# A change to a kernel

A Trainium2 kernel in Tile. Each change is traced through the code before it is run; then its result is given, and at the end why.

## The inputs

From the reference program:

~~~python
kernel_name = 'mk_flamingo_gated_d2_seqx_r8_79eb75'
~~~

The reference program's inputs, by name, type and shape:

~~~text
x: float32 [16, 128, 256]
ctx_2048: float32 [16, 128, 256]
g_xattn: float32 [2]
g_ffn: float32 [2]
L0_xattn_ssm_kernel: float32 [16, 256]
L0_xattn_D: float32 [16]
L0_ffn_w12: float32 [8, 256, 256]
L0_ffn_w3: float32 [8, 256, 128]
L0_ffn_router_w: float32 [8, 256]
L0_ffn_expert_bias: float32 [8]
L0_ffn_sw1: float32 [1024, 256]
L0_ffn_sw2: float32 [1024, 256]
L0_ffn_sw3: float32 [256, 1024]
L1_ffn_Wr: float32 [32, 256]
L1_ffn_br: float32 [32]
L1_ffn_W1: float32 [32, 128, 256]
L1_ffn_W2: float32 [32, 256, 128]
L1_ffn_Ws1: float32 [256, 256]
L1_ffn_Ws2: float32 [256, 256]
~~~

## The kernel

This version passes the check below. Parts that the changes do not touch are left out, as marked.

~~~python
from contextlib import ExitStack
import numpy as np
import concourse.bass as bass
import concourse.tile as tile
from concourse import mybir
from concourse._compat import with_exitstack
from concourse.masks import make_causal_mask, make_identity
F32 = mybir.dt.float32
I32 = mybir.dt.int32
BF16 = mybir.dt.bfloat16
U32 = mybir.dt.uint32
AF = mybir.ActivationFunctionType
ALU = mybir.AluOpType
AX = mybir.AxisListType
P = 128
B = 16
D = 256
KC = D // P
EPS = 1e-5
BIG = 3.0e38
CH = 4
NCHUNK = B // CH
TOK = CH * P
SSM_H, SSM_I = 16, 8
HALF = B // 2
E0, SH0 = 8, 8
E1, SH1, TOPK1, G1 = 32, 2, 6, 8
NT1 = B * TOPK1 + E1 - 1
ROW = D + 2 * TOPK1
GROUPS = [(0, 4), (4, 8), (8, 12), (12, 14), (14, 15), (15, 16)]
GRP = 4
W1_ROW = KC * P + D
W1_END = E1 * W1_ROW
NH, HD = 16, 16
@with_exitstack
def flamingo(ctx: ExitStack, tc: tile.TileContext, a: dict, out: bass.AP):
    nc = tc.nc
    V, S, G, T = nc.vector, nc.scalar, nc.gpsimd, nc.tensor
    base = ctx.enter_context(tc.tile_pool(name="base", bufs=1))
    wpool = ctx.enter_context(tc.tile_pool(name="weights", bufs=1))
    small = ctx.enter_context(tc.tile_pool(name="small", bufs=2))
    dram = ctx.enter_context(tc.tile_pool(name="dram", bufs=1, space=bass.MemoryType.DRAM))
    psum = ctx.enter_context(tc.tile_pool(name="psum", bufs=2, space=bass.MemoryType.PSUM))
    def bank(tag, name, bufs):
        return psum.tile([P, 512], F32, tag=tag, name=name, bufs=bufs)
    xs = [base.tile([P, D], F32, tag=f"x{b}", name=f"x{b}") for b in range(B)]
    def row(name, n):
        t = base.tile([P, n], F32, tag=name, name=name)
        nc.scalar.dma_start(out=t, in_=bass.AP(tensor=a[name].tensor, offset=0, ap=[[0, P], [1, n]]))
        return t
    tg_x, tg_f = row("g_xattn", 2), row("g_ffn", 2)
    d_row = row("L0_xattn_D", SSM_H)
    bias0 = row("L0_ffn_expert_bias", E0)
    br1 = row("L1_ffn_br", E1)
    rw0 = base.tile([P, KC, E0], F32, tag="rw0", name="rw0")
    nc.scalar.dma_start(out=rw0, in_=a["rw0"])
    rw1 = base.tile([P, KC, E1], F32, tag="rw1", name="rw1")
    nc.scalar.dma_start(out=rw1, in_=a["rw1"])
    ws = base.tile([P, SH1, W1_ROW], F32, tag="ws", name="ws")
    ident = base.tile([P, P], F32, tag="ident", name="ident")
    make_identity(nc, ident)
    causal = base.tile([P, P], F32, tag="causal", name="causal")
    make_causal_mask(nc, causal, mask_val=BIG)
    causal_b = base.tile([P, P], BF16, tag="causal_b", name="causal_b")
    V.tensor_copy(causal_b, causal)
    ident_b = base.tile([P, P], BF16, tag="ident_b", name="ident_b")
    V.tensor_copy(ident_b, ident)
    io_i = base.tile([P, E1], I32, tag="io_i", name="io_i")
    G.iota(io_i, pattern=[[1, E1]], base=0, channel_multiplier=0)
    io_f = base.tile([P, E1], F32, tag="io_f", name="io_f")
    V.tensor_copy(io_f, io_i)
    before_me = base.tile([P, P], BF16, tag="before_me", name="before_me")
    V.memset(before_me, 1.0)
    G.affine_select(
        out=before_me, in_=before_me, pattern=[[1, P]], compare_op=ALU.is_gt, fill=0.0, base=0, channel_multiplier=-1
    )
    ones_b = base.tile([P, P], BF16, tag="ones_b", name="ones_b")
    V.memset(ones_b, 1.0)
    cum = [base.tile([P, E1], BF16, tag="cum0", name="cum_start")]
    V.memset(cum[0], 0.0)
    pi = base.tile([P, 1], I32, tag="pi", name="pi")
    G.iota(pi, pattern=[[0, 1]], base=0, channel_multiplier=1)
    pf = base.tile([P, 1], F32, tag="pf", name="pf")
    V.tensor_copy(pf, pi)
    V.tensor_scalar_mul(pf, pf, float(P))
    aside_i = base.tile([P, NT1], I32, tag="aside_i", name="aside_i")
    G.iota(aside_i, pattern=[[P, NT1]], base=0, channel_multiplier=1)
    aside = base.tile([P, NT1], F32, tag="aside", name="aside")
    V.tensor_copy(aside, aside_i)
    places_i = base.tile([P, B, TOPK1], I32, tag="places_i", name="places_i")
    G.iota(places_i, pattern=[[P * TOPK1, B], [1, TOPK1]], base=NT1 * P, channel_multiplier=TOPK1)
    places = base.tile([P, B, TOPK1], F32, tag="places", name="places")
    V.tensor_copy(places, places_i)
    gates = base.tile([P, B, TOPK1], F32, tag="gates", name="gates")
    zrow = base.tile([P, E1], F32, tag="zrow", name="zrow")
    V.memset(zrow, 0.0)
    sent = dram.tile([NT1 * P, ROW], F32, tag="sent", name="sent")
    parts = dram.tile([(NT1 + B * TOPK1) * P, D], F32, tag="parts", name="parts")
    zero = base.tile([P, ROW], F32, tag="zero", name="zero")
    G.memset(zero, 0.0)
    keys = [base.tile([P, KC, 2, P], F32, tag=f"keys{i}", name=f"keys{i}") for i in range(3)]
    for k in keys:
        G.memset(k, 0.0)
    vals = [base.tile([P, NH, 32], F32, tag=f"vals{i}", name=f"vals{i}") for i in range(2)]
# ... lines 105 to 109 left out
    tg_h = base.tile([P, 1], F32, tag="tg_h", name="tg_h")
    V.tensor_scalar_mul(tg_h, tg_f[:, 0:1], 0.5)
    state = {}
    for name, n in [("full", E1), ("shift", E1), ("used", 1)]:
        state[name] = base.tile([P, n], F32, tag=f"{name}0", name=f"{name}_start")
        V.memset(state[name], 0.0)
    owners = base.tile([P, len(GROUPS)], F32, tag="owners", name="owners")
    def norm_T(pool, tiles, dst, label, keep=None, scale=1.0):
        n = len(tiles)
        st = small.tile([P, n, 6], F32, tag="st", name=f"st_{label}", bufs=3)
        mv = small.tile([P, n, 2], F32, tag="mv", name=f"mv_{label}", bufs=3)
        rs = small.tile([P, n], F32, tag="rs", name=f"rs_{label}", bufs=3)
        for i, b in enumerate(tiles):
            V.bn_stats(out=st[:, i, :], in_=xs[b])
            V.bn_aggr(out=mv[:, i, :], in_=st[:, i, :])
        V.tensor_scalar_add(rs, mv[:, :, 1], EPS)
        S.activation(rs, rs, AF.Sqrt)
        V.reciprocal(rs, rs)
        for i in range(0, n, 2):
            tp = bank("tr", f"tp_{label}_{i}", 2)
            m = min(2, n - i)
            for k in range(m):
                if keep is None:
                    xn = pool.tile([P, D], F32, tag="xn", name=f"xn_{label}_{i + k}", bufs=3)
                else:
                    xn = keep(i + k)
                V.tensor_scalar(
                    xn, xs[tiles[i + k]], mv[:, i + k, 0:1], rs[:, i + k : i + k + 1], ALU.subtract, ALU.mult
                )
                for kc in range(KC):
                    at = (k * KC + kc) * P
                    T.transpose(tp[:, at : at + P], xn[:, kc * P : (kc + 1) * P], ident)
            src = tp[:, : m * D].rearrange("p (k c t) -> p k c t", k=m, c=KC)
            S.activation(dst(i // 2), src, AF.Copy, scale=scale)
    with tc.tile_pool(name="conv", bufs=2) as cv:
        toe = [cv.tile([P, 4, D], F32, tag=f"toe{i}", name=f"toe{i}", bufs=1) for i in range(SSM_H // 4)]
        cT = [cv.tile([P, KC, HALF, P], F32, tag=f"cT{i}", name=f"cT{i}", bufs=1) for i in range(2)]
        def load_half(i):
            for b in range(i * HALF, (i + 1) * HALF):
                nc.sync.dma_start(out=xs[b], in_=a["x"][b])
            for kc in range(KC):
                nc.sync.dma_start(out=cT[i][:, kc], in_=a["ctxT"][kc, :, i * HALF : (i + 1) * HALF, :])
        load_half(0)
        han = []
        for i in range(SSM_H // 2):
            u = cv.tile([P, 2, D], F32, tag="han", name=f"han{i}")
            nc.sync.dma_start(
                out=u,
                in_=bass.AP(tensor=a["ssm_rev"].tensor, offset=i * 2 * (P + D), ap=[[1, P], [P + D, 2], [1, D]]),
            )
            han.append(u)
        load_half(1)
        wts = wpool.tile([P, W1_END], F32, tag="w", name="wts0")
        wB = wts[:, : KC * 2 * SH0 * P].rearrange("p (c k n) -> p c k n", c=KC, k=2)
        nc.sync.dma_start(out=wB[:, :, 0], in_=a["sw1"])
        nc.sync.dma_start(out=wB[:, :, 1], in_=a["sw2"])
        at = KC * 2 * SH0 * P
        wC = wts[:, at : at + (SH0 + E0) * D].rearrange("p (b n) -> p b n", n=D)
        at += (SH0 + E0) * D
        nc.sync.dma_start(out=wC[:, :SH0], in_=a["sw3"])
        nc.sync.dma_start(out=wC[:, SH0:], in_=a["w3"])
        wA = wts[:, at : at + KC * E0 * D].rearrange("p (c e n) -> p c e n", c=KC, e=E0)
        nc.sync.dma_start(out=wA, in_=a["w12"])
        for kc in range(KC):
            nc.sync.dma_start(out=ws[:, :, kc * P : (kc + 1) * P], in_=a["Ws1"][:, kc])
        nc.sync.dma_start(out=ws[:, :, KC * P :], in_=a["Ws2"])
        nc.sync.dma_start(
            out=sent.rearrange("(p n) d -> p n d", n=NT1), in_=zero.unsqueeze(1).to_broadcast([P, NT1, ROW])
        )
        eye2 = cv.tile([P, D], F32, tag="eye2", name="eye2", bufs=1)
        V.memset(eye2, 0.0)
        V.tensor_copy(eye2[:, :P], ident)
        for h in range(SSM_H):
            V.scalar_tensor_tensor(
                toe[h // 4][:, h % 4, :], eye2, d_row[:, h : h + 1], han[h // 2][:, h % 2, ::-1], ALU.mult, ALU.add
            )
        def prepare(i):
            qT = cv.tile([P, KC, HALF, P], F32, tag="qT", name=f"qT{i}")
            norm_T(
                cv,
                list(range(i * HALF, (i + 1) * HALF)),
                lambda j: qT[:, :, 2 * j : 2 * j + 2, :].rearrange("p c k t -> p k c t"),
                f"conv{i}",
            )
            return qT
        def convolve(i, qT):
            oT = cv.tile([P, KC, HALF, P], F32, tag="oT", name=f"oT{i}")
            n = HALF * SSM_I
            for h in range(SSM_H):
                hs = slice(h * SSM_I, (h + 1) * SSM_I)
                kv = cv.tile([P, KC, HALF, SSM_I, SSM_I], F32, tag="kv", name=f"kv{i}_{h}", bufs=2)
                full = [P, HALF, SSM_I, SSM_I]
# ... lines 202 to 207 left out
                for lb in range(KC):
# ... lines 209 to 218 left out
                    pr = cv.tile([P, n, SSM_I], F32, tag="pr", name=f"pr{i}_{h}_{lb}", bufs=2)
# ... lines 220 to 237 left out
    work = ctx.enter_context(tc.tile_pool(name="work", bufs=2))
    BIGS = 5
    def chunk_T(c, label, scale=1.0):
        xT = work.tile([P, KC, TOK], F32, tag="xT", name=f"xT_{label}{c}", bufs=4)
        norm_T(
            work,
            list(range(c * CH, (c + 1) * CH)),
            lambda j: xT[:, :, 2 * j * P : 2 * (j + 1) * P].rearrange("p c (k t) -> p k c t", k=2),
            f"{label}{c}",
            scale=scale,
        )
        return xT
    def router(xT, n, rw, ne, label):
        lg = bank("tr", f"lg_{label}", 2)
        for t in range(n):
            for kc in range(KC):
                T.matmul(
                    lg[:, t * ne : (t + 1) * ne],
                    lhsT=xT[:, kc, t * P : (t + 1) * P],
                    rhs=rw[:, kc, :],
                    start=(kc == 0),
                    stop=(kc == KC - 1),
                )
        return lg[:, : n * ne].rearrange("p (t e) -> p t e", t=n)
    def top_mask(score, nt, n, k, label, full=False):
        m8 = small.tile([P, nt, 8], F32, tag="m8", name=f"m8_{label}")
        i8 = small.tile([P, nt, 8], U32, tag="i8", name=f"i8_{label}")
        for t in range(nt):
            V.max(m8[:, t, :], score[:, t, :])
            V.max_index(i8[:, t, :], m8[:, t, :], score[:, t, :])
        f8 = small.tile([P, nt, 8], F32, tag="f8", name=f"f8_{label}")
        V.tensor_copy(f8, i8)
        eq = small.tile([P, nt, k, n], F32, tag=f"eq{n}_{k}", name=f"eq_{label}", bufs=1)
        mask = small.tile([P, nt, n], F32, tag=f"mask{n}", name=f"mask_{label}")
        V.tensor_tensor(
            eq,
            io_f[:, :n].unsqueeze(1).unsqueeze(1).to_broadcast([P, nt, k, n]),
            f8[:, :, :k].unsqueeze(3).to_broadcast([P, nt, k, n]),
            ALU.is_equal,
        )
        V.tensor_reduce(mask, eq.rearrange("p t k n -> p t n k"), AX.X, ALU.add)
        return (m8, f8, eq, mask) if full else mask
    def silu_gate(a_ps, b_ps, out, n, label):
        s = work.tile([P, TOK], F32, tag="act", name=f"silu_{label}", bufs=4)[:, :n]
        S.activation(s, a_ps, AF.Tanh, scale=0.5)
        V.scalar_tensor_tensor(s, s, 1.0, a_ps, ALU.add, ALU.mult)
        V.tensor_tensor(out, s, b_ps, ALU.mult)
    def sigmoid(lg, add, shape, label):
        s = small.tile(shape, F32, tag=f"s{shape[2]}", name=f"s_{label}")
        if add is not None:
            V.tensor_tensor(s, lg, add, ALU.add)
            lg = s
        S.activation(s, lg, AF.Exp, scale=-1.0)
        V.tensor_scalar_add(s, s, 1.0)
        V.reciprocal(s, s)
        return s
    def route0(xT, c):
        shape = [P, CH, E0]
        s = sigmoid(router(xT, CH, rw0, E0, f"r0_{c}"), None, shape, f"r0_{c}")
        sel = small.tile(shape, F32, tag="sel0", name=f"sel0_{c}")
        V.tensor_tensor(sel, s, bias0.unsqueeze(1).to_broadcast(shape), ALU.add)
        mask = top_mask(sel, CH, E0, 2, f"e0_{c}")
        w = small.tile(shape, F32, tag="w0", name=f"w_r0_{c}")
        V.tensor_tensor(w, s, mask, ALU.mult)
        den = small.tile([P, CH], F32, tag="den", name=f"den_r0_{c}", bufs=3)
# ... lines 303 to 306 left out
        gate = small.tile(shape, F32, tag="gate0", name=f"gate_r0_{c}", bufs=2)
        V.tensor_tensor(gate, w, den.unsqueeze(2).to_broadcast(shape), ALU.mult)
        return gate
    def choose1(xT, g):
        b0, b1 = GROUPS[g]
        n = b1 - b0
        shape = [P, n, E1]
        lg = router(xT, n, rw1, E1, f"r1_{g}")
        s = sigmoid(lg, br1.unsqueeze(1).to_broadcast(shape), shape, f"r1_{g}")
        v = s.rearrange("p t (g q) -> p (t g) q", q=4)
        hi = small.tile([P, n * G1, 2], F32, tag="hi", name=f"hi_{g}")
        lo = small.tile([P, n * G1, 2], F32, tag="lo", name=f"lo_{g}")
        V.tensor_tensor(hi, v[:, :, 0:2], v[:, :, 2:4], ALU.max)
        V.tensor_tensor(lo, v[:, :, 0:2], v[:, :, 2:4], ALU.min)
        m1 = small.tile([P, n * G1], F32, tag="m1", name=f"m1_{g}")
        m2 = small.tile([P, n * G1], F32, tag="m2", name=f"m2_{g}")
        m3 = small.tile([P, n * G1], F32, tag="m3", name=f"m3_{g}")
        V.tensor_tensor(m1, hi[:, :, 0], hi[:, :, 1], ALU.max)
        V.tensor_tensor(m2, hi[:, :, 0], hi[:, :, 1], ALU.min)
        V.tensor_tensor(m3, lo[:, :, 0], lo[:, :, 1], ALU.max)
        V.tensor_tensor(m2, m2, m3, ALU.max)
        gw = small.tile([P, n, G1], F32, tag="gw", name=f"gw_{g}")
        V.tensor_tensor(gw.rearrange("p t g -> p (t g)"), m1, m2, ALU.add)
        gmask = top_mask(gw, n, G1, 4, f"g1_{g}")
        ms = small.tile(shape, F32, tag="ms", name=f"ms_{g}")
        V.tensor_tensor(
            ms.rearrange("p t (g q) -> p (t g) q", q=4),
            v,
            gmask.rearrange("p t g -> p (t g)").unsqueeze(2).to_broadcast([P, n * G1, 4]),
            ALU.mult,
        )
        m8, f8, eq, mask = top_mask(ms, n, E1, TOPK1, f"e1_{g}", full=True)
        den = small.tile([P, n], F32, tag="den", name=f"den_r1_{g}", bufs=3)
        V.tensor_reduce(den, m8[:, :, :TOPK1], AX.X, ALU.add)
        V.tensor_scalar_add(den, den, 1e-20)
        V.reciprocal(den, den)
        V.tensor_scalar(den, den, 2.5, tg_f[:, 1:2], ALU.mult, ALU.mult)
        V.tensor_tensor(
            gates[:, b0:b1, :], m8[:, :, :TOPK1], den.unsqueeze(2).to_broadcast([P, n, TOPK1]), ALU.mult
        )
        return f8, eq, mask
    def place1(g, f8, eq, mask):
        b0, b1 = GROUPS[g]
        n = b1 - b0
        shape = [P, n, E1]
        mb = small.tile(shape, BF16, tag="mb", name=f"mb_{g}", bufs=2)
        V.tensor_copy(mb, mask)
        ps = bank("tr", f"pos_{g}", 2)
        for t in range(n):
            nxt = base.tile([P, E1], BF16, tag=f"cum{(b0 + t + 1) % 8}", name=f"cum{b0 + t + 1}")
            at = slice(t * E1, (t + 1) * E1)
            T.matmul(ps[:, at], lhsT=before_me, rhs=mb[:, t, :], start=True, stop=False)
            T.matmul(ps[:, at], lhsT=ones_b, rhs=cum[-1], start=False, stop=True)
            V.tensor_tensor(nxt, cum[-1], mb[:, t, :], ALU.add)
            cum.append(nxt)
        T.matmul(ps[:, n * E1 : (n + 1) * E1], lhsT=ones_b, rhs=cum[-1], start=True, stop=True)
        def new(name, n=E1):
            return base.tile([P, n], F32, tag=f"{name}{(g + 1) % 3}", name=f"{name}_{g}")
        up_i = small.tile([P, E1], I32, tag="up_i", name=f"up_i_{g}")
        V.tensor_scalar_add(up_i, ps[:, n * E1 : (n + 1) * E1], float(P - 1))
        V.tensor_single_scalar(up_i, up_i, -P, op=ALU.bitwise_and)
        full = new("full")
        V.tensor_copy(full, up_i)
        more = small.tile([P, E1], F32, tag="more", name=f"more_{g}")
        V.tensor_tensor(more, full, state["full"], ALU.subtract)
        end = small.tile([P, E1], F32, tag="end", name=f"end_{g}")
        V.tensor_tensor_scan(end, more, zrow, 0.0, ALU.add, ALU.add)
        V.tensor_scalar(end, end, state["used"], None, ALU.add)
        used = new("used", 1)
        V.tensor_copy(used, end[:, E1 - 1 : E1])
        over = small.tile([P, E1], F32, tag="over", name=f"over_{g}")
        V.tensor_scalar(over, end, pf, None, ALU.is_le)
        V.tensor_reduce(owners[:, g : g + 1], over, AX.X, ALU.add)
        jump = small.tile([P, E1], F32, tag="jump", name=f"jump_{g}")
        V.tensor_tensor(jump, end, full, ALU.subtract)
        diff = small.tile([P, E1], F32, tag="diff", name=f"diff_{g}")
        V.tensor_tensor(diff, jump, state["shift"], ALU.subtract)
        slot = small.tile(shape, F32, tag="slot", name=f"slot_{g}", bufs=2)
        rank = ps[:, : n * E1].rearrange("p (t e) -> p t e", t=n)
        V.tensor_tensor(slot, rank, state["full"].unsqueeze(1).to_broadcast(shape), ALU.is_lt)
        V.tensor_tensor(slot, slot, diff.unsqueeze(1).to_broadcast(shape), ALU.mult)
        V.tensor_tensor(slot, rank, slot, ALU.subtract)
        V.tensor_tensor(slot, slot, jump.unsqueeze(1).to_broadcast(shape), ALU.add)
        shift = new("shift")
        V.scalar_tensor_tensor(shift, more, 0.0, diff, ALU.is_gt, ALU.mult)
        V.tensor_tensor(shift, shift, state["shift"], ALU.add)
        state.update(full=full, used=used, shift=shift)
        V.tensor_tensor(eq, eq, slot.unsqueeze(2).to_broadcast([P, n, TOPK1, E1]), ALU.mult)
        dst_f = small.tile([P, n, TOPK1], F32, tag="dst_f", name=f"dstf_{g}", bufs=2)
        V.tensor_reduce(dst_f, eq, AX.X, ALU.add)
        dst = small.tile([P, n, TOPK1], U32, tag="dst", name=f"dst_{g}", bufs=2)
        V.tensor_copy(dst, dst_f)
        return f8, dst
    def up(w, xT, n, name):
        ps = bank("mm", name, 2)[:, :n]
        for kc in range(KC):
            T.matmul(ps, lhsT=w(kc), rhs=xT[:, kc, :n], start=(kc == 0), stop=(kc == KC - 1))
        return ps
    def down(hids, ws, gate, tiles, label):
        o = bank("o", f"o_{label}", 2)
        for k, (t, _) in enumerate(tiles):
            for j, (h, w) in enumerate(zip(hids, ws)):
                T.matmul(
                    o[:, k * D : (k + 1) * D],
                    lhsT=h[:, t * P : (t + 1) * P],
                    rhs=w,
                    start=(j == 0),
                    stop=(j == len(hids) - 1),
                )
        for k, (t, b) in enumerate(tiles):
            V.scalar_tensor_tensor(xs[b], o[:, k * D : (k + 1) * D], gate(t), xs[b], ALU.mult, ALU.add)
    def pairs(b0, b1):
        return [[(b - b0, b) for b in range(i, min(i + 2, b1))] for i in range(b0, b1, 2)]
    def glu(w1, w2, xT, h, label):
        p1 = up(w1, xT, TOK, f"pg_{label}")
        p2 = up(w2, xT, TOK, f"pu_{label}")
        silu_gate(p1, p2, h, TOK, label)
    def ffn0(c, xT, gate):
        shared, steps = [], []
        tiles = pairs(c * CH, (c + 1) * CH)
        def hidden(j):
            if j % 4 == 0:
                big = work.tile([P, 4, TOK], F32, tag="big", name=f"hs{c}_{j}", bufs=BIGS)
                shared.extend(big[:, i, :] for i in range(4))
            cols = slice(j * P, (j + 1) * P)
            glu(lambda kc: wB[:, kc, 0, cols], lambda kc: wB[:, kc, 1, cols], xT, shared[j], f"s{c}_{j}")
        def routed(e, h):
            glu(lambda kc: wA[:, kc, e, :P], lambda kc: wA[:, kc, e, P:], xT, h, f"e{c}_{e}")
# ... lines 435 to 441 left out
        def expert(e):
            hs[e] = work.tile([P, TOK], F32, tag="h", name=f"he{c}_{e}", bufs=3)
            routed(e, hs[e])
        def back(e):
            for i, ts in enumerate(tiles):
                down([hs[e]], [wC[:, SH0 + e, :]], lambda t: gate[:, t, e : e + 1], ts, f"e{c}_{e}_{i}")
# ... lines 448 to 455 left out
    def attend(b, xT):
        kz, v = keys[b % 3], vals[b % 2]
        got = {}
        def load():
            for m in range(2):
                for r in range(4):
                    at = slice(32 * r + HD * m, 32 * r + HD * (m + 1))
                    nc.sync.dma_start(out=kz[at, :, m, :], in_=a["ctxT"][:, at, b, :].rearrange("c p t -> p c t"))
            nc.sync.dma_start(out=v[:, :, :HD], in_=a["ctx"][b].rearrange("t (h d) -> t h d", d=HD))
            got["ex"] = work.tile([P, NH, P], F32, tag="big", name=f"ex{b}", bufs=BIGS)
            got["mn"] = small.tile([P, NH], F32, tag="mx", name=f"mn{b}", bufs=3)
# ... lines 467 to 498 left out
        def turn():
            got["pT"] = pT = work.tile([P, NH, P], F32, tag="big", name=f"pT{b}", bufs=BIGS)
            for r in range(4):
                tp = bank("tr", f"pt{b}_{r}", 2)
                for i in range(4):
                    T.transpose(tp[:, i * P : (i + 1) * P], got["ex"][:, 4 * r + i, :], ident)
                dst = pT[:, 4 * r : 4 * r + 4, :].rearrange("p h t -> p (h t)")
                (S.copy if r == 3 else V.tensor_copy)(dst, tp)
        def values():
# ... lines 508 to 519 left out
            got["oS"] = oS = work.tile([P, NH // 4, P], F32, tag="act", name=f"oS{b}", bufs=4)
            S.copy(oS.rearrange("p j t -> p (j t)"), oT)
        def add():
            o = bank("o", f"av{b}", 2)
            for j in range(NH // 4):
                T.transpose(o[:, j * P : (j + 1) * P], got["oS"][:, j, :], ident)
            o = o.rearrange("p (h d) -> p h d", d=32)
            rd = small.tile([P, NH], F32, tag="rd", name=f"rd{b}", bufs=3)
            V.reciprocal(rd, o[:, :, HD])
            av = work.tile([P, NH, HD], F32, tag="av", name=f"avs{b}")
            V.scalar_tensor_tensor(
                av, o[:, :, :HD], tg_x[:, 1:2], rd.unsqueeze(2).to_broadcast([P, NH, HD]), ALU.mult, ALU.mult
            )
            V.tensor_tensor(xs[b], xs[b], av.rearrange("p h d -> p (h d)"), ALU.add)
        return [lambda: scores(0), lambda: scores(1), turn, values, add]
    def shared1(xT, g):
        b0, b1 = GROUPS[g]
        n = (b1 - b0) * P
        hs = []
        for j in range(SH1):
            ps = up(lambda kc: ws[:, j, kc * P : (kc + 1) * P], xT, n, f"p1_{g}_{j}")
            r = work.tile([P, TOK], F32, tag="act", name=f"relu_{g}_{j}", bufs=4)[:, :n]
            S.activation(r, ps, AF.Relu)
            h = work.tile([P, TOK], F32, tag="h", name=f"h1_{g}_{j}", bufs=3)[:, :n]
            S.activation(h, r, AF.Square)
            hs.append(h)
        for i, ts in enumerate(pairs(b0, b1)):
            down(hs, [ws[:, j, KC * P :] for j in range(SH1)], lambda t: tg_f[:, 1:2], ts, f"sh{g}_{i}")
    scatters = []
    def after(ins, others, reason):
        for other in others:
            tc.add_manual_dep(
                ins.ins,
                other.ins.name,
                mybir.DependencyInfo(mybir.DependencyClass.Sync, mybir.DependencyReason.DATA),
                reason=reason,
            )
    def dispatch(g):
        b0, b1 = GROUPS[g]
        n = b1 - b0
        got = {}
        def norm():
            got["rows"] = rows = [
                work.tile([P, ROW], F32, tag="row", name=f"row{b}", bufs=6) for b in range(b0, b1)
            ]
            got["xT"] = xT = work.tile([P, KC, TOK], F32, tag="xT", name=f"xT1_{g}", bufs=4)
            norm_T(
                work,
                list(range(b0, b1)),
                lambda j: xT[:, :, 2 * j * P : min(2 * j + 2, n) * P].rearrange("p c (k t) -> p k c t", t=P),
                f"f1{g}",
                keep=lambda k: rows[k][:, :D],
            )
        def choose():
            got["chosen"] = choose1(got["xT"], g)
        def send():
            rows = got["rows"]
            expert, dst = place1(g, *got["chosen"])
            for t in range(n):
                V.tensor_scalar_add(rows[t][:, D : D + TOPK1], expert[:, t, :TOPK1], 1.0)
                V.tensor_copy(rows[t][:, D + TOPK1 :], places[:, b0 + t, :])
                for k in range(TOPK1):
                    ins = G.indirect_dma_start(
                        out=sent[:, :],
                        out_offset=bass.IndirectOffsetOnAxis(ap=dst[:, t, k : k + 1], axis=0),
                        in_=rows[t],
                        in_offset=None,
                    )
                    for other in scatters:
                        tc.declare_no_dep(ins.ins, other.ins, reason="no two of the rows sent share a place")
                    scatters.append(ins)
        return [norm, choose, send], lambda: shared1(got["xT"], g)
    def attention(c):
        aT = []
        steps = [lambda: aT.append(chunk_T(c, "at", -(HD**-0.5)))]
        parts = {}
        def part(b, i):
            if b not in parts:
                parts[b] = attend(b, aT[0])
            parts[b][i]()
        b0 = c * CH
        late = []
        for b in range(b0, b0 + CH + 1):
            for now, before in [(0, None), (None, 2), (1, None), (None, 3), (None, 4)]:
                if now is not None and b < b0 + CH:
                    steps.append(lambda b=b, i=now: part(b, i))
                if before is not None and b > b0:
                    steps.append(lambda b=b, i=before: part(b - 1, i))
# ... lines 608 to 613 left out
    def woven(*lists):
        at = [((i + 0.5) / len(l), k, step) for k, l in enumerate(lists) for i, step in enumerate(l)]
        for _, _, step in sorted(at, key=lambda x: x[:2]):
            step()
    def first(c):
        xT = chunk_T(c, "f0")
        return ffn0(c, xT, route0(xT, c))
    woven(first(0))
    late = []
    for c in range(NCHUNK):
        steps, then = attention(c)
        if c + 1 < NCHUNK:
            woven(first(c + 1), steps + late)
        else:
            woven(steps, late)
        late = then
    for step in late:
        step()
    w1 = wpool.tile([P, W1_END], F32, tag="w", name="wts1")
    by_expert = w1.rearrange("p (e n) -> p e n", n=W1_ROW)
    for e0 in range(0, E1, E1 // 4):
        e1 = e0 + E1 // 4
        for kc in range(KC):
            nc.scalar.dma_start(out=by_expert[:, e0:e1, kc * P : (kc + 1) * P], in_=a["W1"][:, kc, e0:e1, :])
        nc.scalar.dma_start(out=by_expert[:, e0:e1, KC * P :], in_=a["W2"][:, e0:e1, :])
    own = base.tile([P, 1], F32, tag="own", name="own")
    V.tensor_reduce(own, owners, AX.X, ALU.add)
    own_i = base.tile([P, 1], I32, tag="own_i", name="own_i")
    V.tensor_copy(own_i, own)
    V.tensor_single_scalar(own_i, own_i, E1 - 1, op=ALU.bitwise_and)
    V.tensor_copy(own, own_i)
    ps = bank("tr", "table", 2)
    T.matmul(ps[:, :P], lhsT=own.to_broadcast([P, P]), rhs=ident, start=True, stop=True)
    owner = base.tile([P, P], F32, tag="owner", name="owner")
    V.tensor_scalar_add(owner, ps[:, :P], 1.0)
    table = base.tile([P, P], I32, tag="table", name="table")
    V.tensor_scalar(table, ps[:, :P], float(W1_ROW), None, ALU.mult)
    results, summed = [], []
    chunk = 0
    def last_tile(c):
        return NT1 - (NCHUNK - 1 - c) * CH * TOPK1
    def combine(c):
        n = P * TOPK1
        for b in range(c * CH, (c + 1) * CH):
            for k0 in range(0, TOPK1, 2):
                part = work.tile([P, 2, D], F32, tag="act", name=f"part{b}_{k0}", bufs=4)
                at = NT1 * P + b * n
                src = parts[at : at + n, :].rearrange("(p k) d -> p k d", k=TOPK1)
                load = nc.sync.dma_start(out=part, in_=src[:, k0 : k0 + 2])
                for ins in results[last_tile(c) :]:
                    tc.declare_no_dep(load.ins, ins.ins, reason="later tiles have no row of a chunk that is summed")
                after(load, results[: last_tile(c)], "a chunk's results come from any of the first tiles")
                summed.append(load)
                for k in range(2):
                    V.scalar_tensor_tensor(
                        xs[b], part[:, k, :], gates[:, b, k0 + k : k0 + k + 1], xs[b], ALU.mult, ALU.add
                    )
            nc.sync.dma_start(out=out[b], in_=xs[b])
    for t in range(NT1):
        if t % GRP == 0:
            n = min(GRP, NT1 - t)
            offsets = nc.values_load_multi_w_load_instructions(
                table[0:1, t : t + n],
                engines=[mybir.EngineType.Activation],
                min_val=0,
                max_val=(E1 - 1) * W1_ROW,
                skip_runtime_bounds_check_because="the table holds numbers of experts times their weights' size",
            )[1]
            rows = work.tile([P, GRP, ROW], F32, tag="big", name=f"got{t}", bufs=BIGS)[:, :n]
            load = nc.sync.dma_start(out=rows, in_=sent[t * P : (t + n) * P, :].rearrange("(g p) d -> p g d", p=P))
            after(load, scatters, "a tile's rows come from any batch")
            mine = small.tile([P, GRP, TOPK1], F32, tag="mine", name=f"mine{t}", bufs=3)[:, :n]
            V.tensor_tensor(
                mine,
                rows[:, :, D : D + TOPK1],
                owner[:, t : t + n].unsqueeze(2).to_broadcast([P, n, TOPK1]),
                ALU.is_equal,
            )
            V.tensor_tensor(mine, mine, rows[:, :, D + TOPK1 :], ALU.mult)
            to_f = small.tile([P, GRP], F32, tag="to_f", name=f"to_f{t}", bufs=3)[:, :n]
            V.tensor_reduce(to_f, mine, AX.X, ALU.add)
            to = small.tile([P, GRP], U32, tag="to", name=f"to{t}", bufs=4)[:, :n]
            V.tensor_tensor(to, to_f, aside[:, t : t + n], ALU.max)
        if t % 2 == 0:
            pair = range(t, min(t + 2, NT1))
            m = len(pair)
            tp = bank("tr", f"xt{t}", 2)
            eh = bank("mm", f"eh{t}", 2)
            eo = bank("o", f"eo{t}", 2)
            wt = work.tile([P, 2, W1_ROW], F32, tag="xT", name=f"wt{t}", bufs=4)
            for i, u in enumerate(pair):
                S.copy(wt[:, i], w1[:, bass.ds(offsets[u % GRP], W1_ROW)])
                for kc in range(KC):
                    at = i * D + kc * P
                    T.transpose(tp[:, at : at + P], rows[:, u % GRP, kc * P : (kc + 1) * P], ident)
            xt = work.tile([P, 2 * D], F32, tag="h", name=f"xts{t}", bufs=3)
            V.tensor_copy(xt[:, : m * D], tp[:, : m * D])
            for i in range(m):
                for kc in range(KC):
                    cols = slice(kc * P, (kc + 1) * P)
                    T.matmul(
                        eh[:, i * P : (i + 1) * P],
                        lhsT=wt[:, i, cols],
                        rhs=xt[:, i * D + kc * P : i * D + (kc + 1) * P],
                        start=(kc == 0),
                        stop=(kc == KC - 1),
                    )
            r = work.tile([P, ROW], F32, tag="row", name=f"er{t}", bufs=6)[:, : m * P]
            S.activation(r, eh[:, : m * P], AF.Relu)
            h = work.tile([P, D], F32, tag="xn", name=f"ehs{t}", bufs=3)[:, : m * P]
            V.tensor_tensor(h, r, eh[:, : m * P], ALU.mult)
            for i in range(m):
                T.matmul(
                    eo[:, i * D : (i + 1) * D],
                    lhsT=h[:, i * P : (i + 1) * P],
                    rhs=wt[:, i, KC * P :],
                    start=True,
                    stop=True,
                )
            y = work.tile([P, 2, D], F32, tag="ey", name=f"ey{t}", bufs=3)
            S.copy(y[:, :m, :].rearrange("p i d -> p (i d)"), eo[:, : m * D])
        ins = G.indirect_dma_start(
            out=parts[:, :],
            out_offset=bass.IndirectOffsetOnAxis(ap=to[:, t % GRP : t % GRP + 1], axis=0),
            in_=y[:, t % 2, :],
            in_offset=None,
        )
        for other in results:
            tc.declare_no_dep(ins.ins, other.ins, reason="no two results share a place")
        for load in summed:
            tc.declare_no_dep(ins.ins, load.ins, reason="later tiles have no row of a chunk that is summed")
        results.append(ins)
        if t + 1 == min(NT1, last_tile(chunk) + 6):
            combine(chunk)
            chunk += 1
def _rows(w):
    w = np.moveaxis(w, -1, 0)
    return np.moveaxis(w.reshape(KC, P, *w.shape[1:]), 0, 1)
def _layout(i):
    blocks = lambda w: np.moveaxis(w.T.reshape(-1, P, w.shape[0]), 0, 1)
    pad = np.zeros((SSM_H, P), np.float32)
    return {
        "x": i["x"],
        "ctx": i["ctx_2048"],
        "ctxT": i["ctx_2048"].transpose(2, 0, 1).reshape(KC, P, B, P),
        "g_xattn": i["g_xattn"],
        "g_ffn": i["g_ffn"],
        "ssm_rev": np.concatenate([i["L0_xattn_ssm_kernel"][:, ::-1], pad], axis=1),
        "L0_xattn_D": i["L0_xattn_D"],
        "L0_ffn_expert_bias": i["L0_ffn_expert_bias"],
# ... lines 764 to 776 left out
def kernel(**inputs):
# ... lines 778 to 782 left out
    for name, v in laid.items():
        v = np.ascontiguousarray(v)
        arrays[f"in_{name}"] = v
        args[name] = nc.dram_tensor(f"in_{name}", v.shape, mybir.dt.from_np(v.dtype), kind="ExternalInput").ap()
    out = nc.dram_tensor("out_0", (B, P, D), F32, kind="ExternalOutput").ap()
# ... lines 788 to 792 left out
~~~

## The check

Each version is built for the chip and then run in the instruction-level simulator with its race detector on. The run must end, and the outputs must be finite and agree with the reference within bounds. A version can fail by a data race, a semaphore race, a deadlock, NaN or inf, wrong values, a read of memory that it has not written, or a refusal by the build. The simulator fills memory that was never written with NaN and refuses most reads of bytes that still belong to an earlier tile. Tile gives a tile its slot at its first write; tiles of one tag take their slots in the order in which the code first writes them, while other ready work may be reordered; a deadlock over slots is found when the kernel is built. The race detector takes semaphore waits and drains, with what follows from them, as order. Queue order serves between TensorE's matmuls and transposes, except in the row-tile case below; on another engine it does not order a compute instruction's write after an earlier compute instruction's read, whatever the distance. It also counts as data races, when nothing orders them, two engines on one PSUM bank and 32-partition quadrant, reads included; two matmuls from different row tiles of one tiling mode into one bank and quadrant; and two Pool instructions in which different Q7 cores both read or both write the same 16 partitions, the cores being counted from each operand's start partition. A wait on an engine's compute instruction covers its earlier compute instructions. Most reads of SBUF or PSUM bytes last written under another tensor's name are refused, padding included.

## Change 1, to the kernel above

~~~diff
--- before.py
+++ after.py
@@ -26,7 +26,6 @@
 E0, SH0 = 8, 8
 E1, SH1, TOPK1, G1 = 32, 2, 6, 8
 NT1 = B * TOPK1 + E1 - 1
-ROW = D + 2 * TOPK1
 GROUPS = [(0, 4), (4, 8), (8, 12), (12, 14), (14, 15), (15, 16)]
 GRP = 4
 W1_ROW = KC * P + D
@@ -83,20 +82,13 @@
     pf = base.tile([P, 1], F32, tag="pf", name="pf")
     V.tensor_copy(pf, pi)
     V.tensor_scalar_mul(pf, pf, float(P))
-    aside_i = base.tile([P, NT1], I32, tag="aside_i", name="aside_i")
-    G.iota(aside_i, pattern=[[P, NT1]], base=0, channel_multiplier=1)
-    aside = base.tile([P, NT1], F32, tag="aside", name="aside")
-    V.tensor_copy(aside, aside_i)
-    places_i = base.tile([P, B, TOPK1], I32, tag="places_i", name="places_i")
-    G.iota(places_i, pattern=[[P * TOPK1, B], [1, TOPK1]], base=NT1 * P, channel_multiplier=TOPK1)
-    places = base.tile([P, B, TOPK1], F32, tag="places", name="places")
-    V.tensor_copy(places, places_i)
+    places = base.tile([P, B, TOPK1], U32, tag="places", name="places")
     gates = base.tile([P, B, TOPK1], F32, tag="gates", name="gates")
     zrow = base.tile([P, E1], F32, tag="zrow", name="zrow")
     V.memset(zrow, 0.0)
-    sent = dram.tile([NT1 * P, ROW], F32, tag="sent", name="sent")
-    parts = dram.tile([(NT1 + B * TOPK1) * P, D], F32, tag="parts", name="parts")
-    zero = base.tile([P, ROW], F32, tag="zero", name="zero")
+    sent = dram.tile([NT1 * P, D], F32, tag="sent", name="sent")
+    parts = dram.tile([NT1 * P, D], F32, tag="parts", name="parts")
+    zero = base.tile([P, D], F32, tag="zero", name="zero")
     G.memset(zero, 0.0)
     keys = [base.tile([P, KC, 2, P], F32, tag=f"keys{i}", name=f"keys{i}") for i in range(3)]
     for k in keys:
@@ -174,7 +166,7 @@
             nc.sync.dma_start(out=ws[:, :, kc * P : (kc + 1) * P], in_=a["Ws1"][:, kc])
         nc.sync.dma_start(out=ws[:, :, KC * P :], in_=a["Ws2"])
         nc.sync.dma_start(
-            out=sent.rearrange("(p n) d -> p n d", n=NT1), in_=zero.unsqueeze(1).to_broadcast([P, NT1, ROW])
+            out=sent.rearrange("(p n) d -> p n d", n=NT1), in_=zero.unsqueeze(1).to_broadcast([P, NT1, D])
         )
         eye2 = cv.tile([P, D], F32, tag="eye2", name="eye2", bufs=1)
         V.memset(eye2, 0.0)
@@ -276,7 +268,7 @@
             ALU.is_equal,
         )
         V.tensor_reduce(mask, eq.rearrange("p t k n -> p t n k"), AX.X, ALU.add)
-        return (m8, f8, eq, mask) if full else mask
+        return (m8, eq, mask) if full else mask
     def silu_gate(a_ps, b_ps, out, n, label):
         s = work.tile([P, TOK], F32, tag="act", name=f"silu_{label}", bufs=4)[:, :n]
         S.activation(s, a_ps, AF.Tanh, scale=0.5)
@@ -335,7 +327,7 @@
             gmask.rearrange("p t g -> p (t g)").unsqueeze(2).to_broadcast([P, n * G1, 4]),
             ALU.mult,
         )
-        m8, f8, eq, mask = top_mask(ms, n, E1, TOPK1, f"e1_{g}", full=True)
+        m8, eq, mask = top_mask(ms, n, E1, TOPK1, f"e1_{g}", full=True)
         den = small.tile([P, n], F32, tag="den", name=f"den_r1_{g}", bufs=3)
         V.tensor_reduce(den, m8[:, :, :TOPK1], AX.X, ALU.add)
         V.tensor_scalar_add(den, den, 1e-20)
@@ -344,8 +336,8 @@
         V.tensor_tensor(
             gates[:, b0:b1, :], m8[:, :, :TOPK1], den.unsqueeze(2).to_broadcast([P, n, TOPK1]), ALU.mult
         )
-        return f8, eq, mask
-    def place1(g, f8, eq, mask):
+        return eq, mask
+    def place1(g, eq, mask):
         b0, b1 = GROUPS[g]
         n = b1 - b0
         shape = [P, n, E1]
@@ -394,9 +386,7 @@
         V.tensor_tensor(eq, eq, slot.unsqueeze(2).to_broadcast([P, n, TOPK1, E1]), ALU.mult)
         dst_f = small.tile([P, n, TOPK1], F32, tag="dst_f", name=f"dstf_{g}", bufs=2)
         V.tensor_reduce(dst_f, eq, AX.X, ALU.add)
-        dst = small.tile([P, n, TOPK1], U32, tag="dst", name=f"dst_{g}", bufs=2)
-        V.tensor_copy(dst, dst_f)
-        return f8, dst
+        V.tensor_copy(places[:, b0:b1, :], dst_f)
     def up(w, xT, n, name):
         ps = bank("mm", name, 2)[:, :n]
         for kc in range(KC):
@@ -560,7 +550,7 @@
         got = {}
         def norm():
             got["rows"] = rows = [
-                work.tile([P, ROW], F32, tag="row", name=f"row{b}", bufs=6) for b in range(b0, b1)
+                work.tile([P, D], F32, tag="row", name=f"row{b}", bufs=6) for b in range(b0, b1)
             ]
             got["xT"] = xT = work.tile([P, KC, TOK], F32, tag="xT", name=f"xT1_{g}", bufs=4)
             norm_T(
@@ -568,20 +558,18 @@
                 list(range(b0, b1)),
                 lambda j: xT[:, :, 2 * j * P : min(2 * j + 2, n) * P].rearrange("p c (k t) -> p k c t", t=P),
                 f"f1{g}",
-                keep=lambda k: rows[k][:, :D],
+                keep=lambda k: rows[k],
             )
         def choose():
             got["chosen"] = choose1(got["xT"], g)
         def send():
             rows = got["rows"]
-            expert, dst = place1(g, *got["chosen"])
+            place1(g, *got["chosen"])
             for t in range(n):
-                V.tensor_scalar_add(rows[t][:, D : D + TOPK1], expert[:, t, :TOPK1], 1.0)
-                V.tensor_copy(rows[t][:, D + TOPK1 :], places[:, b0 + t, :])
                 for k in range(TOPK1):
                     ins = G.indirect_dma_start(
                         out=sent[:, :],
-                        out_offset=bass.IndirectOffsetOnAxis(ap=dst[:, t, k : k + 1], axis=0),
+                        out_offset=bass.IndirectOffsetOnAxis(ap=places[:, b0 + t, k : k + 1], axis=0),
                         in_=rows[t],
                         in_offset=None,
                     )
@@ -644,32 +632,33 @@
     V.tensor_copy(own, own_i)
     ps = bank("tr", "table", 2)
     T.matmul(ps[:, :P], lhsT=own.to_broadcast([P, P]), rhs=ident, start=True, stop=True)
-    owner = base.tile([P, P], F32, tag="owner", name="owner")
-    V.tensor_scalar_add(owner, ps[:, :P], 1.0)
     table = base.tile([P, P], I32, tag="table", name="table")
     V.tensor_scalar(table, ps[:, :P], float(W1_ROW), None, ALU.mult)
-    results, summed = [], []
-    chunk = 0
-    def last_tile(c):
-        return NT1 - (NCHUNK - 1 - c) * CH * TOPK1
-    def combine(c):
-        n = P * TOPK1
-        for b in range(c * CH, (c + 1) * CH):
-            for k0 in range(0, TOPK1, 2):
-                part = work.tile([P, 2, D], F32, tag="act", name=f"part{b}_{k0}", bufs=4)
-                at = NT1 * P + b * n
-                src = parts[at : at + n, :].rearrange("(p k) d -> p k d", k=TOPK1)
-                load = nc.sync.dma_start(out=part, in_=src[:, k0 : k0 + 2])
-                for ins in results[last_tile(c) :]:
-                    tc.declare_no_dep(load.ins, ins.ins, reason="later tiles have no row of a chunk that is summed")
-                after(load, results[: last_tile(c)], "a chunk's results come from any of the first tiles")
-                summed.append(load)
-                for k in range(2):
-                    V.scalar_tensor_tensor(
-                        xs[b], part[:, k, :], gates[:, b, k0 + k : k0 + k + 1], xs[b], ALU.mult, ALU.add
-                    )
-            nc.sync.dma_start(out=out[b], in_=xs[b])
-    for t in range(NT1):
+    stores, gathers = [], []
+    def last_tile(b):
+        return (b + 1) * TOPK1 + E1 - 1
+    def combine(b):
+        early = [s for t, s in stores if t < last_tile(b)]
+        for k0 in range(0, TOPK1, 2):
+            part = work.tile([P, 2, D], F32, tag="act", name=f"part{b}_{k0}", bufs=4)
+            for k in range(2):
+                gather = G.indirect_dma_start(
+                    out=part[:, k, :],
+                    out_offset=None,
+                    in_=parts[:, :],
+                    in_offset=bass.IndirectOffsetOnAxis(ap=places[:, b, k0 + k : k0 + k + 1], axis=0),
+                )
+                for t, ins in stores:
+                    if t >= last_tile(b):
+                        tc.declare_no_dep(gather.ins, ins.ins, reason="later tiles have no row of a batch summed")
+                after(gather, early, "a batch's results come from any of the first tiles")
+                gathers.append(gather)
+            for k in range(2):
+                at = slice(k0 + k, k0 + k + 1)
+                V.scalar_tensor_tensor(xs[b], part[:, k, :], gates[:, b, at], xs[b], ALU.mult, ALU.add)
+        nc.sync.dma_start(out=out[b], in_=xs[b])
+    done = 0
+    for t in range(0, NT1, 2):
         if t % GRP == 0:
             n = min(GRP, NT1 - t)
             offsets = nc.values_load_multi_w_load_instructions(
@@ -679,73 +668,56 @@
                 max_val=(E1 - 1) * W1_ROW,
                 skip_runtime_bounds_check_because="the table holds numbers of experts times their weights' size",
             )[1]
-            rows = work.tile([P, GRP, ROW], F32, tag="big", name=f"got{t}", bufs=BIGS)[:, :n]
+            rows = work.tile([P, GRP, D], F32, tag="xT", name=f"got{t}", bufs=4)[:, :n]
             load = nc.sync.dma_start(out=rows, in_=sent[t * P : (t + n) * P, :].rearrange("(g p) d -> p g d", p=P))
             after(load, scatters, "a tile's rows come from any batch")
-            mine = small.tile([P, GRP, TOPK1], F32, tag="mine", name=f"mine{t}", bufs=3)[:, :n]
-            V.tensor_tensor(
-                mine,
-                rows[:, :, D : D + TOPK1],
-                owner[:, t : t + n].unsqueeze(2).to_broadcast([P, n, TOPK1]),
-                ALU.is_equal,
+            wt = work.tile([P, GRP, W1_ROW], F32, tag="big", name=f"wt{t}", bufs=BIGS)
+            for i in range(n):
+                S.copy(wt[:, i], w1[:, bass.ds(offsets[i], W1_ROW)])
+        pair = range(t % GRP, t % GRP + min(2, NT1 - t))
+        m = len(pair)
+        tp = bank(("tr", "sc")[t // 2 % 2], f"xt{t}", 2)
+        eh = bank("mm", f"eh{t}", 2)
+        eo = bank("o", f"eo{t}", 2)
+        for i, g in enumerate(pair):
+            for kc in range(KC):
+                at = i * D + kc * P
+                T.transpose(tp[:, at : at + P], rows[:, g, kc * P : (kc + 1) * P], ident)
+        xt = work.tile([P, 2 * D], F32, tag="h", name=f"xts{t}", bufs=3)
+        V.tensor_copy(xt[:, : m * D], tp[:, : m * D])
+        for i, g in enumerate(pair):
+            for kc in range(KC):
+                cols = slice(kc * P, (kc + 1) * P)
+                T.matmul(
+                    eh[:, i * P : (i + 1) * P],
+                    lhsT=wt[:, g, cols],
+                    rhs=xt[:, i * D + kc * P : i * D + (kc + 1) * P],
+                    start=(kc == 0),
+                    stop=(kc == KC - 1),
+                )
+        r = work.tile([P, D], F32, tag="row", name=f"er{t}", bufs=6)[:, : m * P]
+        S.activation(r, eh[:, : m * P], AF.Relu)
+        h = work.tile([P, D], F32, tag="xn", name=f"ehs{t}", bufs=3)[:, : m * P]
+        V.tensor_tensor(h, r, eh[:, : m * P], ALU.mult)
+        for i, g in enumerate(pair):
+            T.matmul(
+                eo[:, i * D : (i + 1) * D],
+                lhsT=h[:, i * P : (i + 1) * P],
+                rhs=wt[:, g, KC * P :],
+                start=True,
+                stop=True,
             )
-            V.tensor_tensor(mine, mine, rows[:, :, D + TOPK1 :], ALU.mult)
-            to_f = small.tile([P, GRP], F32, tag="to_f", name=f"to_f{t}", bufs=3)[:, :n]
-            V.tensor_reduce(to_f, mine, AX.X, ALU.add)
-            to = small.tile([P, GRP], U32, tag="to", name=f"to{t}", bufs=4)[:, :n]
-            V.tensor_tensor(to, to_f, aside[:, t : t + n], ALU.max)
-        if t % 2 == 0:
-            pair = range(t, min(t + 2, NT1))
-            m = len(pair)
-            tp = bank("tr", f"xt{t}", 2)
-            eh = bank("mm", f"eh{t}", 2)
-            eo = bank("o", f"eo{t}", 2)
-            wt = work.tile([P, 2, W1_ROW], F32, tag="xT", name=f"wt{t}", bufs=4)
-            for i, u in enumerate(pair):
-                S.copy(wt[:, i], w1[:, bass.ds(offsets[u % GRP], W1_ROW)])
-                for kc in range(KC):
-                    at = i * D + kc * P
-                    T.transpose(tp[:, at : at + P], rows[:, u % GRP, kc * P : (kc + 1) * P], ident)
-            xt = work.tile([P, 2 * D], F32, tag="h", name=f"xts{t}", bufs=3)
-            V.tensor_copy(xt[:, : m * D], tp[:, : m * D])
-            for i in range(m):
-                for kc in range(KC):
-                    cols = slice(kc * P, (kc + 1) * P)
-                    T.matmul(
-                        eh[:, i * P : (i + 1) * P],
-                        lhsT=wt[:, i, cols],
-                        rhs=xt[:, i * D + kc * P : i * D + (kc + 1) * P],
-                        start=(kc == 0),
-                        stop=(kc == KC - 1),
-                    )
-            r = work.tile([P, ROW], F32, tag="row", name=f"er{t}", bufs=6)[:, : m * P]
-            S.activation(r, eh[:, : m * P], AF.Relu)
-            h = work.tile([P, D], F32, tag="xn", name=f"ehs{t}", bufs=3)[:, : m * P]
-            V.tensor_tensor(h, r, eh[:, : m * P], ALU.mult)
-            for i in range(m):
-                T.matmul(
-                    eo[:, i * D : (i + 1) * D],
-                    lhsT=h[:, i * P : (i + 1) * P],
-                    rhs=wt[:, i, KC * P :],
-                    start=True,
-                    stop=True,
-                )
-            y = work.tile([P, 2, D], F32, tag="ey", name=f"ey{t}", bufs=3)
-            S.copy(y[:, :m, :].rearrange("p i d -> p (i d)"), eo[:, : m * D])
-        ins = G.indirect_dma_start(
-            out=parts[:, :],
-            out_offset=bass.IndirectOffsetOnAxis(ap=to[:, t % GRP : t % GRP + 1], axis=0),
-            in_=y[:, t % 2, :],
-            in_offset=None,
+        y = work.tile([P, 2, D], F32, tag="ey", name=f"ey{t}", bufs=3)
+        S.copy(y[:, :m, :].rearrange("p i d -> p (i d)"), eo[:, : m * D])
+        ins = nc.sync.dma_start(
+            out=parts[t * P : (t + m) * P, :].rearrange("(i p) d -> p i d", p=P), in_=y[:, :m, :]
         )
-        for other in results:
-            tc.declare_no_dep(ins.ins, other.ins, reason="no two results share a place")
-        for load in summed:
-            tc.declare_no_dep(ins.ins, load.ins, reason="later tiles have no row of a chunk that is summed")
-        results.append(ins)
-        if t + 1 == min(NT1, last_tile(chunk) + 6):
-            combine(chunk)
-            chunk += 1
+        for gather in gathers:
+            tc.declare_no_dep(ins.ins, gather.ins, reason="later tiles have no row of a batch summed")
+        stores.append((t, ins))
+        while done < B and t + m >= min(NT1, last_tile(done) + 5):
+            combine(done)
+            done += 1
 def _rows(w):
     w = np.moveaxis(w, -1, 0)
     return np.moveaxis(w.reshape(KC, P, *w.shape[1:]), 0, 1)
~~~

### Trace

1. Hunks in order.
 - `ROW` goes.
 - `aside` and the iota `places` go; `places` becomes U32 [P, 16, 6], written in `place1`.
 - `sent`, `zero` and the `row` tiles shrink to D columns; `parts` shrinks to NT1 * P rows.
 - `top_mask`, `choose1` and `place1` stop passing `f8`; `dst` is replaced by `places[:, b0:b1, :]`.
 - `send` uses `places` for scatter offsets; the two V writes into each row go.
 - `owner`, `mine` and `to` go.
 - `combine` works per batch, with gathers on Pool from `parts`, and a new `last_tile(b)`.
 - The tile loop steps by 2. `got` moves to tag `xT`, `wt` to tag `big`, and `tp` alternates between `tr` and `sc`.
 - Results leave by a plain sync DMA to `parts`.

2. Sizes. `got` is 4 * 256 * 4 = 4096 bytes, equal to the `xT` tile of 2 * 512 * 4. `W1_ROW` is 512, so `wt` is 4 * 512 * 4 = 8192 bytes, equal to `big`. No tag grows in SBUF, and several tiles vanish. The `tr`, `mm`, `o` and `sc` tags at two banks each would make eight; the other use of `sc` is presumably in left-out lines (`scores`), so nothing is concluded against it.

3. Loop ends. NT1 = 16*6 + 31 = 127. At t=0, n=4 and pair is 0..1; at t=2, pair is 2..3 with the same `rows` and `wt`. At t=124, n=3 and pair 0..1; at t=126, pair is range(2, 3), m=1, and `rows[:, 2]` and `wt[:, 2]` were written. The last store covers `parts` rows 126*128 to 127*128. Shapes agree and all of `parts` is eventually written.

4. Operands of the gather. `part[:, k, :]` is [P, D] in SBUF, the offsets are a [P, 1] U32 column of `places`, and the DMA is issued from Pool, where the Trainium skill puts indirect DMAs. `places` is written by `V.tensor_copy(places[:, b0:b1, :], dst_f)` before both its readers. Dropping the row tail leaves `rows[k]` fully written by `norm_T`, so the scatters read no stale bytes.

5. Could slots deadlock? Tags in the loop include `xT` 4 deep, `big` 5, `act` 4, `ey` 3. A `wt` waits for matmuls of a group five back. A `part` waits for the V additions of an earlier combine, which wait for gathers of earlier stores only. No wait points forward.

6. Does each gather wait for every store that holds its rows? `early` has the stores with `t < last_tile(b)`, and the others are explicitly released by `declare_no_dep`. So the claim rests on `(b + 1) * TOPK1 + E1 - 1` bounding the tiles of batch b. Before, `last_tile(c)` was 127 - (3 - c) * 24: 55, 79, 103, 127, that is, six per batch at the end of a chunk of four, plus 31.

7. How places are given out. `place1` runs once per group, and GROUPS still begins (0, 4), (4, 8), (8, 12). `full` is each expert's cumulative count after the whole group, rounded up to 128. `end` scans `more` over experts and adds `state["used"]`. Ranks below the old `full` keep the old shift; others get `jump`. New tiles are laid expert by expert for the whole group, so a row of its first batch may land in the last expert's new tile. The sound bound uses b1 of the group: 6*b1 + 31. For b=0 that is 55, while the new formula gives 37; for b=4 it is 79 against 61; for b=8, 103 against 85; for b=9, 103 against 91.

8. Is the gap reached with likely counts? Stores go in pairs and `last_tile(b)` is odd, so `early` covers tiles up to 6b + 37.
 - Group 0 has 4*128*6 = 3072 assignments, 96 per expert on average. With even loads that is about 32 tiles, so b=0 (to tile 37) may be safe.
 - After group 1 an expert has about 192, two tiles, total about 64, new tiles near 32..63. Batch 4 is covered to 61. An expert in the last two tiles is unsafe when batch 4's roughly 24 rows overflow its leftover of about 32; count spread makes that quite possible.
 - After group 2 the mean is 288, three tiles, new tiles near 64..95. Batch 9 is covered to 91. By its end the cumulative count is about 240 of 256, so any of the last four experts somewhat above average spills into tiles 92..95. Batch 8, covered to 85, has ten or so experts beyond, but more leftover.
 - The router loads need not be even, which raises the chance at each place. Groups 3 to 5 are much looser: b=12 is covered to 109, with about 100 expected.

9. Does the `+ 5` delay close it? `combine(9)` is written once t + m >= 96, so tiles 92..95 have their stores earlier in the code. The sync stores and the Pool gather are different queues, and the Trainium skill says that only the completion semaphore orders a DMA's read after another's write. The gather's waits for data and slots are `early`, the `part` slot (V additions of an earlier batch) and `places`. None follows from the stores at t=92 or 94. Code distance therefore orders nothing.

10. Can a later wait cover it by accident? The slot wait is on V's earlier additions, themselves behind older gathers; a store's completion is waited for by reuse of `y` three pairs on, on ScalarE, which no gather waits for directly. No covering line appears in the printed code.

11. Remaining order. Scatters into `sent` keep `after(load, scatters, ...)`, and the zeroing write keeps its tracked dependency. The stores hit disjoint ranges of `parts`. The declared absence of a dependency between later stores and older gathers fails by the same bound: a later store may write rows that the gather reads.

12. Weighing. The per-batch bound is unsound against group-wise placing, and the release at `if t >= last_tile(b)` removes the ordering. Whether real rows hit the gap depends on the routing, with batches 4, 8 and 9 the likeliest. If they do, gather and store touch the same DRAM rows unordered, which should show as a data race; reading those rows still unwritten is the other face of it. The forecast is a data race, with a pass left open if counts happen to stay inside.

Verdict before the run: it fails with a data race (chance of passing: 24 in 100).

### Result

The version produced NaN or inf.

~~~text
NonfiniteError: parts_135 has 1024 nan elements, 3.125% of the runs that the gather moves
~~~

## Trying a fix

Step 7 found it: `last_tile(b)` counts batches, while places go out per group. In the message, 1024 NaN elements are four rows of 256, 3.125% of a gather's 128 rows, read from `parts` before their stores. The bound must use the end of the batch's group.

~~~diff
--- before.py
+++ after.py
@@ -637,5 +637,5 @@
     stores, gathers = [], []
     def last_tile(b):
-        return (b + 1) * TOPK1 + E1 - 1
+        return next(e for s, e in GROUPS if s <= b < e) * TOPK1 + E1 - 1
     def combine(b):
         early = [s for t, s in stores if t < last_tile(b)]
~~~

With group end e, at most 6*e + 31 tiles hold rows, so the bounds become 55, 79, 103, 115, 121 and 127. Both `early` and the released stores follow them, and each combine is written after all its stores. Four batches now combine together, twelve `part` tiles through four slots, but every wait points backward. A second fault, such as a semaphore race among sync stores and Pool gathers, could have been hidden; a pass is likelier. Chance of passing: 86 in 100.

The patched version passed the check.

The pass bears the group bound out on the inputs run, and the count of at most 6*e + 31 tiles holds for any routing; the patched version was not run on a chip. The patch cures the fault: each gather now waits for every store that can hold its batch's rows. The per-batch combine stays, but its start moves later, as from t + m = 42 to 60 for batch 0. "Four batches now combine together" holds in the first three groups only; later ones combine two, one and one. No further place needs mending.

## Why change 1 failed

A gather must wait for all tiles in which its group may have been given places. `place1` allots tiles once per group, expert by expert, so the group's end sets the bound, not the batch's. The original kernel was protected by whole-chunk bounds. A chip would be harmed (not run): the Trainium skill says only the completion semaphore orders a DMA's read after another's write, so stale HBM bytes could enter the sums.

The trace in hindsight. Steps 6 to 8 found the real cause and their bounds recount correctly. The error is in step 12, "which should show as a data race; reading those rows still unwritten is the other face of it". It assumed without checking that the race report would come first. Each row of `parts` has just one store and no zero fill, so a gather that runs before that store reads the NaN fill.

Step 9 looked only at tiles 92..95, whose stores precede `combine(9)` in the code. It missed the plainer half, which step 11 only touches ("a later store may write rows that the gather reads") without numbers: `combine(b)` is written once t + m reaches 6b + 42 (127 for the last batch), so stores of tile 6b + 42 and beyond come after the gather in the code itself. For batches 0, 4 and 8 the sound bound reaches past that (55 against 42, 79 against 66, 103 against 90). Comparing those numbers would have made NaN a result to weigh beside the race, though which tiles held the four rows is not shown.

To carry over. When a combine step is split from per-chunk to per-batch, derive its tile bound from the unit by which places are allotted. If the buffer is written only once and never filled, a gather ahead of its store can show as NaN, not as a race.
